# A change to a kernel

A Trainium2 kernel in raw Bass. Each change is traced through the code before it is run; then its result is given, and at the end why.

## The inputs

The reference program's inputs, by name, type and shape:

~~~text
x: float32 [32, 256, 128]
L0_tok_filt: float32 [8, 128]
L0_tok_W_k: float32 [1024, 64]
L0_tok_b_k: float32 [64]
L0_attn_Wq: float32 [64, 64]
L0_attn_bq: float32 [64]
L0_attn_Wk: float32 [64, 64]
L0_attn_bk: float32 [64]
L0_attn_Wv: float32 [64, 64]
L0_attn_bv: float32 [64]
L0_attn_Wo: float32 [64, 64]
L0_attn_bo: float32 [64]
L0_ffn_Wg: float32 [64, 8]
L0_ffn_bg: float32 [8]
L0_ffn_bias: float32 [8]
L0_ffn_W1: float32 [8, 64, 128]
L0_ffn_b1: float32 [8, 128]
L0_ffn_W2: float32 [8, 128, 64]
L0_ffn_b2: float32 [8, 64]
~~~

## The kernel

This version passes the check below. Parts that the changes do not touch are left out, as marked.

~~~python
from contextlib import ExitStack
import numpy as np
import concourse.bass as bass
from concourse import mybir
F32 = mybir.dt.float32
F32R = mybir.dt.float32r
U32 = mybir.dt.uint32
ALU = mybir.AluOpType
ACT = mybir.ActivationFunctionType
AX = mybir.AxisListType
SEQS, LEN, DIN = 32, 256, 128
TAPS, D = 8, 64
WIN = LEN - TAPS
HALF = WIN // 2
PAIR = 2
GROUPS = SEQS // PAIR
TOK = PAIR * WIN
EXPERTS, HID = 8, 128
EPAIRS = EXPERTS // 2
CHUNKS = 2 * PAIR
# ... lines 21 to 24 left out
HTAPS = TAPS // 2
SPAN = WIN + HTAPS
C_BTOK, C_BQ, C_BK, C_BO, C_B1, C_B2, C_FILT, C_BV = 0, 1, 2, 3, 4, 12, 16, 24
NCOLS = 25
# ... lines 29 to 32 left out
def audio_tower(nc, xt, wtok, cols, const, wqk, wv, wot, rows, bdg, w1, w2, out, weights_dram):
    ctx = ExitStack()
    with ctx:
# ... lines 36 to 45 left out
        col = sb("col", [128, NCOLS])
# ... lines 47 to 60 left out
        wg_sb = sb("wg_sb", [128, 2 * EXPERTS])
        w1_sb = sb("w1_sb", [128, EXPERTS, HID])
        w1_hi = sb("w1_hi", [128, EXPERTS, HID], F32R)
        w1_lo = sb("w1_lo", [128, EXPERTS, HID], F32R)
# ... lines 65 to 69 left out
        x_sb = [sb(f"x{i}", [128, PAIR, LEN]) for i in range(2)]
        x_hi = sb("x_hi", [128, PAIR, LEN], F32R)
        x_lo = sb("x_lo", [128, PAIR, LEN], F32R)
        late = sb("late", [D, PAIR, WIN])
        hsum = sb("hsum", [128, WIN])
        h = [sb(f"h{i}", [128, WIN]) for i in range(2)]
        h2 = [sb(f"h2_{i}", [128, WIN]) for i in range(2)]
# ... lines 77 to 79 left out
        xn = sb("xn", [128, WIN])
        xn2 = sb("xn2", [128, WIN])
        ts = sb("ts", [128, TOK], F32R)
        xs = [sb(f"xs{i}", [128, TOK], F32R) for i in range(2)]
        qs = sb("qs", [128, TOK], F32R)
        kk = sb("kk", [128, 2, TOK], F32R)
# ... lines 86 to 95 left out
        top = sb("top", [128, CHUNKS, 8])
# ... lines 97 to 99 left out
        dlt = sb("dlt", [128, CHUNKS])
        eg = sb("eg", [128, CHUNKS])
# ... lines 102 to 108 left out
        cw = sb("cw", [128, EXPERTS, CHUNKS])
        ct_sb = sb("ct_sb", [CHUNKS * EXPERTS, HALF])
        cb = sb("cb", [128, EPAIRS, TOK])
        hid = [sb(f"hid{i}", [128, TOK]) for i in range(4)]
        acc = [sb(f"acc{i}", [128, TOK]) for i in range(2)]
        total = sb("total", [128, TOK])
        bank_h = [bank("bank_h0"), bank("bank_h1")]
        bank_y = [bank("bank_y0"), bank("bank_y1")]
        bank_s = [bank("bank_s0"), bank("bank_s1")]
        bank_a = bank("bank_a")
        bank_b = bank("bank_b")
# ... lines 120 to 122 left out
        par_moe = sem("par_moe")
# ... lines 124 to 126 left out
        set_dve = sem("set_dve")
        set_pe = sem("set_pe")
        passed = sem("passed")
        x_in = [sem("x_in0"), sem("x_in1")]
        o_out = [sem("o_out0"), sem("o_out1")]
        xh_ready = sem("xh_ready")
        xl_ready = sem("xl_ready")
        conv_done = sem("conv_done")
        late_ready = sem("late_ready")
        hsum_ready = sem("hsum_ready")
        h_ready = sem("h_ready")
# ... lines 138 to 142 left out
        xn_ready = sem("xn_ready")
        xn2_ready = sem("xn2_ready")
        thi = sem("thi")
        tlo = sem("tlo")
        xhi = sem("xhi")
        xlo = sem("xlo")
        qk_done = sem("qk_done")
        qkh_ready = sem("qkh_ready")
        qkl_ready = sem("qkl_ready")
        k_copied = sem("k_copied")
# ... lines 153 to 163 left out
        pt_ready = sem("pt_ready")
        pv_done = sem("pv_done")
        h2_ready = sem("h2_ready")
        gate_done = sem("gate_done")
        topk = sem("topk")
        dlt_ready = sem("dlt_ready")
        eg_ready = sem("eg_ready")
        ct_done = sem("ct_done")
        ct_ready = sem("ct_ready")
        cb_in = [sem("cb_in0"), sem("cb_in1")]
        ct_stored = sem("ct_stored")
        l1_done = sem("l1_done")
        hid_ready = [sem("hid_even"), sem("hid_odd")]
        y_done = sem("y_done")
        acc_ready = sem("acc_ready")
        sum_ready = sem("sum_ready")
        fin_done = sem("fin_done")
        out_ready = sem("out_ready")
        WARMUP = 12
# ... lines 183 to 199 stand in the diff
                                     ALU.subtract)
        def add(eng, m, p):
            eng.wait_ge(acc_ready, 4 * m + p + 1)
            if p == 1:
                after(eng, fin_done, m)
                eng.tensor_tensor(total[:, :], acc[0][:, :], acc[1][:, :], ALU.add).then_inc(sum_ready, 1)
            else:
                eng.wait_ge(sum_ready, 3 * m + p - 1)
                eng.tensor_tensor(total[:, :], total[:, :], acc[p % 2][:, :], ALU.add).then_inc(sum_ready, 1)
        block = ctx.enter_context(nc.Block())
        @block.sync
        def _(sp):
            sp.dma_start(wtok_sb[:, :, :], wtok).then_inc(par_conv, 16)
            sp.dma_start(cst[:, :], const).then_inc(par_const, 16)
# ... lines 214 to 216 left out
            for dst, src in ((w1_sb[0:D, :, :], w1), (w1_sb[D:128, :, :], w1), (w2_sb[:, :, :], w2),
                             (wg_sb[:, :], bdg)):
                sp.dma_start(dst, src).then_inc(par_moe, 16)
            def store_weights(m):
                hold(sp, ct_ready, m + 1)
                for half in range(2):
                    after_hold(sp, cb_in[half], 32 * m)
                sp.dma_start(weights_dram.rearrange("e (j t) -> (e j) t", j=CHUNKS),
                             ct_sb[:, :]).then_inc(ct_stored, 16)
            def spread(m, half):
                if half == 0:
                    hold(sp, ct_stored, 16 * m + 16)
                    after_hold(sp, acc_ready, 4 * m)
                for s in range(2):
# ... lines 231 to 254 stand in the diff
        @block.gpsimd
        def _(pool):
            pool.memset(eps[:, :], EPS).then_inc(set_pool, 1)
            def scale(n, b):
                pool.wait_ge(rm_ready, 2 * n + b + 1)
# ... lines 260 to 278 stand in the diff
            act.add_instruction(mybir.InstLoadActFuncSet(
                name=nc.get_next_instruction_name(), engine=mybir.EngineType.Activation, ins=[], outs=[],
                act_func_set_id=EXP_LN_SET))
            act.dma_start(col[:, :], cols).then_inc(par_conv, 16)
            act.dma_start(x_sb[0][:, :, :], xt[0]).then_inc(x_in[0], 16)
            def exps(n, b):
                act.wait_ge(nmax_ready, 2 * n + b + 1)
                after(act, pt_done, 2 * n + b - 1)
                after(act, rs_ready, 2 * n + b - 1)
                for i in range(2):
                    last = act.activation(p_sb[b][0:HALF, i, :], bank_s[b][0:HALF, i * WIN:(i + 1) * WIN], ACT.Exp,
                                          bias=nmax[0:HALF, b, i:i + 1], accum_out=psum_p[0:HALF, b, i:i + 1])
                last.then_inc(ex_ready, 1)
            def relu(m, e):
                p, s = e // 2, e % 2
                act.wait_ge(l1_done, 8 * m + e + 1)
                after(act, y_done, 4 * m + p - 1)
                act.activation(hid[2 * (p % 2) + s][:, :], bank_h[s][:, 0:TOK], ACT.Relu,
                               bias=col[:, C_B1 + e:C_B1 + e + 1]).then_inc(hid_ready[s], 1)
            def square(g, which, src):
# ... lines 299 to 307 stand in the diff
            def high_parts(dst, src):
                act.activation(dst[0:D, 0:WIN], src[0:D, :], ACT.Copy)
                return act.activation(dst[D:128, WIN:TOK], src[D:128, :], ACT.Copy)
            def turned(n, b):
                act.wait_ge(pt_done, 2 * n + b + 1)
                after(act, pv_done, n)
                act.activation(pt_sb[b][0:HALF, :, :], bank_s[b][0:HALF, 0:TOK].rearrange("p (a b) -> p a b", a=2),
                               ACT.Copy).then_inc(pt_ready, 1)
            def later_taps(c):
                act.wait_ge(conv_done, c + 1)
                after(act, hsum_ready, c)
# ... lines 319 to 386 stand in the diff
            dve.memset(warm[:, :], 0.0).then_inc(warm_ready, 1)
            dve.wait_ge(par_conv, 16 * N_CONV)
            dve.tensor_tensor(wconv[:, :, :, :], wtok_sb[:, :, :].rearrange("p (s f) k -> p f s k", s=2),
                              col[:, C_FILT:C_FILT + TAPS].rearrange("p (s f) -> p f s", s=2).unsqueeze(3)
                              .to_broadcast([128, HTAPS, 2, D]), ALU.mult).then_inc(set_conv, 1)
# ... lines 392 to 395 left out
            dve.tensor_tensor(wconv_lo[:, :, :], wide_w, wconv_hi[:, :, :].bitcast(F32),
                              ALU.subtract).then_inc(set_conv, 1)
            def attention_parameters():
# ... lines 399 to 414 left out
                dve.tensor_copy(bval[:, PAIR * D:VCOLS], row[:, R_QK0:R_QK0 + 4]).then_inc(set_dve, 1)
            def value_weights():
                dve.wait_ge(set_pe, 1)
                for b in range(PAIR):
                    rows_b = slice(b * D, b * D + D)
                    dve.tensor_copy(wval[rows_b, b * D:b * D + D], bank_y[0][rows_b, 0:D])
                    last = dve.tensor_copy(bval[:, b * D:b * D + D], bank_y[0][:, D:2 * D])
                last.then_inc(set_dve, 1)
            def expert_parameters():
                dve.wait_ge(par_moe, 16 * N_MOE)
                dve.tensor_copy(w1_hi[:, :, :], w1_sb[:, :, :]).then_inc(set_dve, 1)
# ... lines 426 to 437 stand in the diff
                after(dve, sum_ready, 3 * m + (-1, 0, 1, 1)[p])
                dve.scalar_tensor_tensor(out=acc[p % 2][:, :], in0=bank_y[p % 2][:, 0:TOK],
                                         scalar=col[:, C_B2 + p:C_B2 + p + 1], in1=cb[:, p, :], op0=ALU.add,
                                         op1=ALU.mult).then_inc(acc_ready, 1)
            def rowmax(n, b):
                dve.wait_ge(sc_done, 2 * n + b + 1)
                after(dve, ex_ready, 2 * n + b - 1)
                dve.tensor_reduce(nmax[0:HALF, b, :], bank_s[b][0:HALF, 0:TOK].rearrange("p (a b) -> p a b", a=2),
                                  AX.X, ALU.max, negate=True).then_inc(nmax_ready, 1)
            def recip(n, b):
                dve.wait_ge(ex_ready, 2 * n + b + 1)
                after(dve, p_ready, 2 * n + b - 1)
                dve.reciprocal(rsum[0:HALF, b, :], psum_p[0:HALF, b, :]).then_inc(rs_ready, 1)
                dve.wait_ge(rs_ready, 2 * n + b + 1)
                dve.wait_ge(mask_ready, n + 1)
                dve.tensor_tensor(rmask[0:HALF, b, :], rsum[0:HALF, b, :], mask[0:HALF, :, b],
                                  ALU.mult).then_inc(rm_ready, 1)
            T = slice(0, HALF)
# ... lines 456 to 459 left out
            def seen(m, k):
                dve.wait_ge(topk, TOPK * m + k)
            def logits(m):
                dve.wait_ge(gate_done, m + 1)
                dve.tensor_tensor(lg[T, :, :].rearrange("p (b i) e -> p i b e", b=PAIR),
                                  bank_s[0][T, 0:CHUNKS * EXPERTS].rearrange("p (i b e) -> p i b e", i=2, b=PAIR),
                                  gbias[T, :].rearrange("p (i b e) -> p i b e", i=2, b=PAIR), ALU.add).then_inc(topk, 1)
            def largest(m):
                hold(dve, topk, TOPK * m + 1)
                for j in range(CHUNKS):
                    last = dve.max(top[T, j, :], lg[T, j, :])
                last.then_inc(topk, 1)
            def difference(m):
# ... lines 473 to 478 stand in the diff
            def denominator(m):
                seen(m, 3)
                dve.tensor_copy(topf[T, :, :], topi[T, :, 0:2]).then_inc(topk, 1)
                dve.wait_ge(eg_ready, m + 1)
                dve.tensor_scalar(den[T, :], eg[T, :], 1.0, None, ALU.add).then_inc(topk, 1)
            def one_hot(m):
                iota = by_chunk(row[T, R_IOTA:R_IOTA + 32])
                seen(m, 5)
                dve.reciprocal(gw1[T, :], den[T, :]).then_inc(topk, 1)
                dve.tensor_tensor(oh1[T, :, :], iota, wide(topf[T, :, 0]), ALU.is_equal)
                dve.tensor_tensor(oh2[T, :, :], iota, wide(topf[T, :, 1]), ALU.is_equal).then_inc(topk, 1)
            def weights(m):
                seen(m, 6)
                dve.tensor_tensor(gw2[T, :], eg[T, :], gw1[T, :], ALU.mult).then_inc(topk, 1)
                seen(m, 7)
                dve.tensor_tensor(cw1[T, :, :], oh1[T, :, :], wide(gw1[T, :]), ALU.mult)
            def second_weight(m):
                seen(m, 8)
                dve.tensor_tensor(cw2[T, :, :], oh2[T, :, :], wide(gw2[T, :]), ALU.mult).then_inc(topk, 1)
            def both_weights(m):
                seen(m, 9)
                after(dve, ct_done, m)
                dve.tensor_tensor(cw[T, :, :].rearrange("p e j -> p j e"), cw1[T, :, :], cw2[T, :, :],
                                  ALU.add).then_inc(topk, 1)
            def both_taps(c):
                dve.wait_ge(late_ready, c + 1)
                after(dve, h_ready, c)
                for b in range(PAIR):
                    last = dve.tensor_tensor(hsum[b * D:b * D + D, :], bank_a[0:D, b * SPAN:b * SPAN + WIN],
                                             late[:, b, :], ALU.add)
                last.then_inc(hsum_ready, 1)
# ... lines 510 to 516 stand in the diff
                after(dve, tlo, c)
                dve.tensor_tensor(xn[:, :], bank_b[:, 0:WIN], rstd[0][:, :], ALU.mult).then_inc(xn_ready, 1)
            def normalise_2(n):
                dve.wait_ge(rsd[1], n + 1)
                after(dve, gate_done, n)
                after(dve, xlo, n)
                dve.tensor_tensor(xn2[:, :], bank_s[0][:, 0:WIN], rstd[1][:, :], ALU.mult).then_inc(xn2_ready, 1)
            def keep_values(c):
                dve.wait_ge(v_done, c + 1)
                after(dve, pv_done, c)
                dve.tensor_tensor(v_sb[0:HALF, :, :],
                                  bank_s[1][0:HALF, 0:2 * VCOLS].rearrange("p (a b) -> p a b", a=2),
                                  bval[0:HALF, :].unsqueeze(1).to_broadcast([HALF, 2, VCOLS]),
                                  ALU.add).then_inc(v_ready, 1)
            def low_queries(c):
                dve.wait_ge(qkh_ready, c + 1)
                dve.scalar_tensor_tensor(out=qs[D:128, :], in0=bank_b[0:D, 0:TOK], scalar=bqk[0:D, :],
                                         in1=qs[0:D, :].bitcast(F32), op0=ALU.add,
                                         op1=ALU.subtract).then_inc(qkl_ready, 1)
            def low_keys(c):
                dve.wait_ge(qkh_ready, c + 1)
                dve.scalar_tensor_tensor(out=kk[D:128, 1, :], in0=bank_b[D:128, 0:TOK], scalar=bqk[D:128, :],
                                         in1=kk[D:128, 0, :].bitcast(F32), op0=ALU.add,
                                         op1=ALU.subtract).then_inc(qkl_ready, 1)
            def masks(c):
                dve.wait_ge(v_ready, c + 1)
                dve.tensor_scalar(kmask[0:HALF, :, :], v_sb[0:HALF, :, 130:132], 0.0, None,
                                  ALU.not_equal).then_inc(kmask_ready, 1)
                dve.wait_ge(kmask_ready, c + 1)
# ... lines 546 to 623 stand in the diff
                for k in steps:
                    w, x, j = passes[k]
# ... lines 626 to 633 stand in the diff
                    last = pe.matmul(bank_a[:, 0:PAIR * SPAN].rearrange("p (a b) -> p a b", a=PAIR), w[:, j, :],
                                     x[:, :, j:j + SPAN], start=(k == 0), stop=(k == len(passes) - 1))
                if len(passes) - 1 in steps:
                    last.then_inc(conv_done, 1)
            def scores(n, b):
                pe.wait_ge(k_copied, 16 * n + 16)
                pe.wait_ge(qkl_ready, 2 * n + 2)
# ... lines 641 to 644 left out
                for i in range(2):
                    for part in range(2):
                        last = pe.matmul(bank_s[b][0:HALF, i * WIN:(i + 1) * WIN],
                                         qs[:, b * WIN + i * HALF:b * WIN + (i + 1) * HALF],
                                         kk[:, part, b * WIN:(b + 1) * WIN], start=(part == 0), stop=(part == 1))
                last.then_inc(sc_done, 1)
            def turn_p(n, b):
                pe.wait_ge(p_ready, 2 * n + b + 1)
                for j in range(2):
                    for i in range(2):
                        at = j * WIN + i * HALF
                        last = pe.transpose(bank_s[b][0:HALF, at:at + HALF],
                                            p_sb[b][0:HALF, i, j * HALF:(j + 1) * HALF], ident[0:HALF, 0:HALF])
# ... lines 658 to 674 stand in the diff
                pe.wait_ge(hid_ready[1], 4 * m + p + 1)
                after(pe, acc_ready, 4 * m + p - 1)
                for s in range(2):
                    last = pe.matmul(bank_y[p % 2][s * D:s * D + D, 0:TOK], w2_sb[:, 2 * p + s, :],
                                     hid[2 * (p % 2) + s][:, :], start=True, stop=True)
                last.then_inc(y_done, 1)
            def centre(g, which, dst, src):
                pe.matmul(dst[:, 0:WIN], center, src[:, :], start=True, stop=True).then_inc(cen[which], 1)
            def variance(g, which, dst):
                pe.wait_ge(sqr[which], g + 1)
                pe.matmul(dst[:, WIN:2 * WIN], meanof, sq[which][:, :], start=True, stop=True).then_inc(var[which], 1)
            def parameter_products():
                pe.wait_ge(par_attn, 16 * N_ATTN)
                pe.wait_ge(set_dve, 3)
                for b in range(PAIR):
                    pe.matmul(bank_y[0][b * D:b * D + D, 0:D], wv_sb[:, :], wot_sb[:, :], start=True, stop=True)
                pe.matmul(bank_y[0][:, D:2 * D], bv_wide[:, :], wot_sb[:, :], start=True, stop=True).then_inc(set_pe, 1)
            pe.wait_ge(warm_ready, 1)
            for _ in range(WARMUP):
                pe.matmul(bank_h[0][:, 0:128], warm[:, :], warm[:, :], start=True, stop=True)
# ... lines 695 to 711 stand in the diff
                    for b in range(PAIR):
                        last = pe.matmul(bank_s[0][b * D:b * D + D, 0:WIN], v_sb[0:HALF, j, b * D:b * D + D],
                                         pt_sb[b][0:HALF, j, :], start=(j == 0), stop=(j == 1))
                last.then_inc(pv_done, 1)
# ... lines 716 to 725 stand in the diff
                after(pe, out_ready, c - 2)
                for i in range(2):
# ... lines 728 to 803 stand in the diff
    same = (half[:, None] == half[None, :]).astype(np.float32)
    eye = np.eye(128, dtype=np.float32)
    return np.concatenate([eye, eye - same / D, same / D, np.tile(np.eye(D, dtype=np.float32), (2, 1))],
                          axis=1).astype(np.float32)
# ... lines 808 to 849 left out
    weights_dram = nc.dram_tensor("weights", [EXPERTS, TOK], F32).ap()
# ... lines 851 to 853 left out
~~~

## The check

Each version is built for the chip and then run in the instruction-level simulator with its race detector on. The run must end, and the outputs must be finite and agree with the reference within bounds. A version can fail by a data race, a semaphore race, a deadlock, NaN or inf, wrong values, a read of memory that it has not written, or a refusal by the build. The simulator fills memory that was never written with NaN and refuses most reads of bytes that still belong to an earlier tile.

## Change 1, to the kernel above

~~~diff
--- before.py
+++ after.py
@@ -183,17 +183,19 @@
         N_CONV, N_ATTN, N_MOE = 2, 5, 4
         TOPK = 10
         def after(eng, s, value):
-            if not isinstance(value, int) or value > 0:
+            if value > 0:
                 eng.wait_ge(s, value)
         def hold(eng, s, value):
             eng.wait_ge(s, value)
             eng.sem_inc(passed, 1)
         def after_hold(eng, s, value):
-            if not isinstance(value, int) or value > 0:
+            if value > 0:
                 hold(eng, s, value)
+        def live(g):
+            return 0 <= g < GROUPS
         def run(iteration):
-            for t in range(-2, GROUPS + 2):
-                iteration(t, t % 2, t + 2 < GROUPS, -1 <= t < GROUPS - 1, 0 <= t < GROUPS, 1 <= t <= GROUPS, t >= 2)
+            for t in range(-1, GROUPS + 4):
+                iteration(t)
         def low_parts(eng, dst, src):
             eng.tensor_tensor(dst[D:128, 0:WIN], src[0:D, :], dst[0:D, 0:WIN].bitcast(F32), ALU.subtract)
             return eng.tensor_tensor(dst[0:D, WIN:TOK], src[D:128, :], dst[D:128, WIN:TOK].bitcast(F32),
@@ -231,24 +233,30 @@
                     src = weights_dram.rearrange("(p s) t -> s p t", s=2)[s:s + 1, 2 * half:2 * half + 2, :]
                     sp.dma_start(cb[s * D:s * D + D, 2 * half:2 * half + 2, :],
                                  src.to_broadcast([D, 2, TOK])).then_inc(cb_in[half], 16)
-            def iteration(t, odd, d_, c_, n_, m_, f_):
-                d, c, m, f = t + 2, t + 1, t - 1, t - 2
-                if d_:
-                    after_hold(sp, xh_ready, d - 1)
-                    after_hold(sp, xl_ready, d - 1)
-                    if not (isinstance(t, int) and d == 0):
-                        sp.dma_start(x_sb[odd][:, :, :], xt[d]).then_inc(x_in[odd], 16)
-                if m_:
+            def load(d):
+                after_hold(sp, xh_ready, d - 1)
+                after_hold(sp, xl_ready, d - 1)
+                sp.dma_start(x_sb[d % 2][:, :, :], xt[d]).then_inc(x_in[d % 2], 16)
+            def copy_keys(n):
+                hold(sp, qkl_ready, 2 * n + 2)
+                sp.dma_start(kk[0:D, :, :].bitcast(F32), kk[D:128, :, :].bitcast(F32)).then_inc(k_copied, 16)
+            def store(f):
+                hold(sp, out_ready, f + 1)
+                sp.dma_start(out[f], h2[f % 2][:, :]).then_inc(o_out[f % 2], 16)
+            def iteration(t):
+                c, m, f = t - 1, t - 3, t - 4
+                if live(f):
+                    spread(f, 1)
+                if live(t + 1):
+                    if t + 1 > 0:
+                        load(t + 1)
+                if live(m):
                     store_weights(m)
-                if f_:
-                    hold(sp, out_ready, f + 1)
-                    sp.dma_start(out[f], h2[odd][:, :]).then_inc(o_out[odd], 16)
-                if m_:
                     spread(m, 0)
-                    spread(m, 1)
-                if c_:
-                    hold(sp, qkl_ready, 2 * c + 2)
-                    sp.dma_start(kk[0:D, :, :].bitcast(F32), kk[D:128, :, :].bitcast(F32)).then_inc(k_copied, 16)
+                if live(f):
+                    store(f)
+                if live(c):
+                    copy_keys(c)
             run(iteration)
             for i in range(2):
                 sp.wait_ge(o_out[i], 16 * GROUPS // 2)
@@ -260,19 +268,21 @@
                 pool.tensor_tensor(p_sb[b][0:HALF, :, :], p_sb[b][0:HALF, :, :],
                                    rmask[0:HALF, b, :].unsqueeze(2).to_broadcast([HALF, 2, WIN]),
                                    ALU.mult).then_inc(p_ready, 1)
-            def iteration(t, odd, d_, c_, n_, m_, f_):
-                d, n, m, f = t + 2, t, t - 1, t - 2
-                if f_:
-                    add(pool, f, 2)
-                if n_:
+            def low_inputs(d):
+                pool.wait_ge(xh_ready, d + 1)
+                pool.tensor_tensor(x_lo[:, :, :], x_sb[d % 2][:, :, :], x_hi[:, :, :].bitcast(F32),
+                                   ALU.subtract).then_inc(xl_ready, 1)
+            def iteration(t):
+                n, f = t - 2, t - 4
+                if live(f):
+                    add(pool, f, 1)
+                if live(n):
                     scale(n, 0)
                     scale(n, 1)
-                if d_:
-                    pool.wait_ge(xh_ready, d + 1)
-                    pool.tensor_tensor(x_lo[:, :, :], x_sb[odd][:, :, :], x_hi[:, :, :].bitcast(F32),
-                                       ALU.subtract).then_inc(xl_ready, 1)
-                if m_:
-                    add(pool, m, 1)
+                if live(f):
+                    add(pool, f, 2)
+                if live(t + 1):
+                    low_inputs(t + 1)
             run(iteration)
         @block.scalar
         def _(act):
@@ -299,9 +309,10 @@
                 act.wait_ge(cen[which], g + 1)
                 after(act, var[which], g)
                 act.activation(sq[which][:, :], src[:, 0:WIN], ACT.Square).then_inc(sqr[which], 1)
-            def rsqrt(g, which, src, used):
+            def log_variance(g, which, src):
                 act.wait_ge(var[which], g + 1)
                 act.activation(lnv[which][:, :], src[:, WIN:2 * WIN], ACT.Ln, bias=eps[:, :]).then_inc(lnd[which], 1)
+            def inverse_deviation(g, which, used):
                 act.wait_ge(lnd[which], g + 1)
                 after(act, used, g)
                 act.activation(rstd[which][:, :], lnv[which][:, :], ACT.Exp, scale=-0.5).then_inc(rsd[which], 1)
@@ -319,68 +330,84 @@
                 act.activation(late[:, :, :],
                                bank_a[D:128, 0:PAIR * SPAN].rearrange("p (a b) -> p a b", a=PAIR)[:, :, HTAPS:SPAN],
                                ACT.Identity, bias=col[D:128, C_BTOK:C_BTOK + 1]).then_inc(late_ready, 1)
-            def high_queries_keys(c):
+            def high_queries(c):
                 act.wait_ge(qk_done, c + 1)
                 after(act, sc_done, 2 * c)
                 act.activation(qs[0:D, :], bank_b[0:D, 0:TOK], ACT.Identity, bias=bqk[0:D, :])
+            def high_keys(c):
                 act.activation(kk[D:128, 0, :], bank_b[D:128, 0:TOK], ACT.Identity,
                                bias=bqk[D:128, :]).then_inc(qkh_ready, 1)
             act.wait_ge(par_conv, 16 * N_CONV)
             act.wait_ge(set_pool, 1)
-            def iteration(t, odd, d_, c_, n_, m_, f_):
-                d, c, n, m = t + 2, t + 1, t, t - 1
-                if m_:
+            def high_inputs(d):
+                act.wait_ge(x_in[d % 2], 8 * (d - d % 2) + 16)
+                after(act, conv_done, d)
+                act.activation(x_hi[:, :, :], x_sb[d % 2][:, :, :], ACT.Copy).then_inc(xh_ready, 1)
+            def high_tokens(c):
+                act.wait_ge(xn_ready, c + 1)
+                after(act, qk_done, c)
+                high_parts(ts, xn).then_inc(thi, 1)
+            def high_tokens_2(n):
+                act.wait_ge(xn2_ready, n + 1)
+                after(act, l1_done, 8 * (n - 1))
+                high_parts(xs[n % 2], xn2).then_inc(xhi, 1)
+            def rectify(d):
+                act.wait_ge(hsum_ready, d + 1)
+                after(act, h2_ready, d - 1)
+                act.activation(h[d % 2][:, :], hsum[:, :], ACT.Relu).then_inc(h_ready, 1)
+            def gate_exp(n):
+                act.wait_ge(dlt_ready, n + 1)
+                act.activation(eg[0:HALF, :], dlt[0:HALF, :], ACT.Exp).then_inc(eg_ready, 1)
+            def iteration(t):
+                d, c, n, m, f = t, t - 1, t - 2, t - 3, t - 4
+                if live(n):
+                    exps(n, 0)
+                if live(f):
+                    relu(f, 7)
+                if live(n):
+                    exps(n, 1)
+                if live(c):
+                    high_tokens(c)
+                if live(d):
+                    later_taps(d)
+                if live(m):
+                    relu(m, 0)
                     relu(m, 1)
-                if n_:
-                    exps(n, 1)
-                if m_:
-                    relu(m, 2)
-                    relu(m, 3)
-                if c_:
-                    rsqrt(c, 0, bank_b, xn_ready)
-                if d_:
-                    act.wait_ge(x_in[odd], 8 * (d - odd) + 16)
-                    after(act, conv_done, d)
-                    act.activation(x_hi[:, :, :], x_sb[odd][:, :, :], ACT.Copy).then_inc(xh_ready, 1)
-                if c_:
-                    act.wait_ge(xn_ready, c + 1)
-                    after(act, qk_done, c)
-                    high_parts(ts, xn).then_inc(thi, 1)
-                if n_:
+                if live(n):
                     turned(n, 0)
                     turned(n, 1)
-                if m_:
+                if live(d + 1):
+                    high_inputs(d + 1)
+                if live(m):
+                    relu(m, 2)
+                if live(c):
+                    high_queries(c)
+                if live(m):
+                    relu(m, 3)
+                if live(c):
+                    high_keys(c)
+                if live(n):
+                    square(n, 1, bank_s[0])
+                if live(m):
                     relu(m, 4)
-                if c_:
-                    high_queries_keys(c)
-                if n_:
-                    square(n, 1, bank_s[0])
-                if m_:
+                if live(d):
+                    rectify(d)
+                if live(n):
+                    log_variance(n, 1, bank_s[0])
+                    inverse_deviation(n, 1, xn2_ready)
+                if live(d):
+                    square(d, 0, bank_b)
+                if live(m):
                     relu(m, 5)
-                if n_:
-                    rsqrt(n, 1, bank_s[0], xn2_ready)
-                if d_:
-                    later_taps(d)
-                if n_:
-                    act.wait_ge(xn2_ready, n + 1)
-                    after(act, l1_done, 8 * (n - 1))
-                    high_parts(xs[odd], xn2).then_inc(xhi, 1)
-                if m_:
                     relu(m, 6)
-                if d_:
-                    act.wait_ge(hsum_ready, d + 1)
-                    after(act, h2_ready, d - 1)
-                    act.activation(h[odd][:, :], hsum[:, :], ACT.Relu).then_inc(h_ready, 1)
-                if m_:
-                    relu(m, 7)
-                if n_:
-                    act.wait_ge(dlt_ready, n + 1)
-                    act.activation(eg[0:HALF, :], dlt[0:HALF, :], ACT.Exp).then_inc(eg_ready, 1)
-                    relu(n, 0)
-                if d_:
-                    square(d, 0, bank_b)
-                if c_:
-                    exps(c, 0)
+                if live(n):
+                    high_tokens_2(n)
+                if live(d):
+                    log_variance(d, 0, bank_b)
+                if live(n):
+                    gate_exp(n)
+                if live(d):
+                    inverse_deviation(d, 0, xn_ready)
             run(iteration)
         @block.vector
         def _(dve):
@@ -426,12 +453,6 @@
                 dve.wait_ge(set_dve, 5)
                 dve.tensor_tensor(w1_lo[:, :, :], w1_sb[:, :, :], w1_hi[:, :, :].bitcast(F32),
                                   ALU.subtract).then_inc(set_dve, 1)
-            def relu(m, e):
-                p, s = e // 2, e % 2
-                dve.wait_ge(l1_done, 8 * m + e + 1)
-                after(dve, y_done, 4 * m + p - 1)
-                dve.tensor_scalar(hid[2 * (p % 2) + s][:, :], bank_h[s][:, 0:TOK],
-                                  col[:, C_B1 + e:C_B1 + e + 1], 0.0, ALU.add, ALU.max).then_inc(hid_ready[s], 1)
             def weigh(m, p):
                 dve.wait_ge(y_done, 4 * m + p + 1)
                 dve.wait_ge(cb_in[p // 2], 32 * m + 32)
@@ -473,6 +494,7 @@
                 seen(m, 2)
                 dve.tensor_tensor(dlt[T, :], top[T, :, 1], top[T, :, 0], ALU.subtract).then_inc(dlt_ready, 1)
             def indices(m):
+                seen(m, 2)
                 for j in range(CHUNKS):
                     last = dve.max_index(topi[T, j, :], top[T, j, :], lg[T, j, :])
                 last.then_inc(topk, 1)
@@ -510,7 +532,7 @@
             def keep_weights(m):
                 dve.wait_ge(ct_done, m + 1)
                 after(dve, ct_stored, 16 * m)
-                dve.tensor_copy(ct_sb[:, :], bank_a[0:CHUNKS * EXPERTS, WIN:WIN + HALF]).then_inc(ct_ready, 1)
+                dve.tensor_copy(ct_sb[:, :], bank_b[0:CHUNKS * EXPERTS, 0:HALF]).then_inc(ct_ready, 1)
             def normalise(c):
                 dve.wait_ge(rsd[0], c + 1)
                 after(dve, v_done, c)
@@ -546,78 +568,84 @@
                 dve.scalar_tensor_tensor(out=mask[0:HALF, :, :], in0=v_sb[0:HALF, :, 128:130], scalar=0.0,
                                          in1=kmask[0:HALF, :, :], op0=ALU.not_equal,
                                          op1=ALU.mult).then_inc(mask_ready, 1)
-            def iteration(t, odd, d_, c_, n_, m_, f_):
-                d, c, n, m, f = t + 2, t + 1, t, t - 1, t - 2
-                if f_:
+            def low_tokens(c):
+                dve.wait_ge(thi, c + 1)
+                low_parts(dve, ts, xn).then_inc(tlo, 1)
+            def low_tokens_2(n):
+                dve.wait_ge(xhi, n + 1)
+                low_parts(dve, xs[n % 2], xn2).then_inc(xlo, 1)
+            def residual(n):
+                dve.wait_ge(pv_done, n + 1)
+                after(dve, o_out[n % 2], 8 * (n - n % 2))
+                dve.scalar_tensor_tensor(out=h2[n % 2][:, :], in0=bank_s[0][:, 0:WIN], scalar=col[:, C_BO:C_BO + 1],
+                                         in1=h[n % 2][:, :], op0=ALU.add, op1=ALU.add).then_inc(h2_ready, 1)
+            def final(f):
+                dve.wait_ge(fin_done, f + 1)
+                dve.tensor_tensor(h2[f % 2][:, :], bank_s[1][:, 0:WIN], h2[f % 2][:, :], ALU.add).then_inc(out_ready, 1)
+            def iteration(t):
+                d, c, n, m, f = t, t - 1, t - 2, t - 3, t - 4
+                if live(c):
+                    normalise(c)
+                if live(m):
+                    one_hot(m)
+                if live(n):
+                    rowmax(n, 1)
+                if live(m):
+                    weights(m)
+                    second_weight(m)
+                if live(n):
+                    recip(n, 0)
+                if live(m):
+                    both_weights(m)
+                    low_tokens_2(m)
+                if live(n):
+                    recip(n, 1)
+                if live(m):
+                    keep_weights(m)
+                if live(f):
                     weigh(f, 2)
-                if m_:
-                    keep_weights(m)
-                if f_:
                     weigh(f, 3)
-                if n_:
-                    recip(n, 1)
-                if f_:
+                if live(c):
+                    low_tokens(c)
+                    if c == 0:
+                        value_weights()
+                if live(f):
                     add(dve, f, 3)
-                if c_:
-                    normalise(c)
-                if f_:
-                    dve.wait_ge(fin_done, f + 1)
-                    dve.tensor_tensor(h2[odd][:, :], bank_s[1][:, 0:WIN], h2[odd][:, :], ALU.add).then_inc(out_ready, 1)
-                if c_:
-                    dve.wait_ge(thi, c + 1)
-                    low_parts(dve, ts, xn).then_inc(tlo, 1)
-                    if isinstance(t, int) and c == 0:
-                        value_weights()
-                if n_:
-                    dve.wait_ge(pv_done, n + 1)
-                    after(dve, o_out[odd], 8 * (n - odd))
-                    dve.scalar_tensor_tensor(out=h2[odd][:, :], in0=bank_s[0][:, 0:WIN], scalar=col[:, C_BO:C_BO + 1],
-                                             in1=h[odd][:, :], op0=ALU.add, op1=ALU.add).then_inc(h2_ready, 1)
-                if c_:
+                    final(f)
+                if live(d):
+                    both_taps(d)
+                    if d == 0:
+                        attention_parameters()
+                if live(n):
+                    residual(n)
+                if live(c):
                     low_queries(c)
                     low_keys(c)
-                    if isinstance(t, int) and c == 0:
+                    if c == 0:
                         expert_parameters()
-                if m_:
+                if live(m):
                     weigh(m, 0)
+                if live(c):
+                    keep_values(c)
+                    masks(c)
+                if live(n):
+                    normalise_2(n)
+                if live(m):
                     weigh(m, 1)
-                if c_:
-                    keep_values(c)
-                if n_:
-                    normalise_2(n)
-                if c_:
-                    masks(c)
-                if d_:
-                    both_taps(d)
-                    if isinstance(t, int) and d == 0:
-                        attention_parameters()
-                if n_:
+                if live(n):
                     logits(n)
-                    dve.wait_ge(xhi, n + 1)
-                    low_parts(dve, xs[odd], xn2).then_inc(xlo, 1)
                     largest(n)
                     difference(n)
                     indices(n)
-                if c_:
+                if live(c):
                     rowmax(c, 0)
-                if n_:
+                if live(n):
                     denominator(n)
-                if n_:
-                    one_hot(n)
-                if c_:
-                    rowmax(c, 1)
-                if n_:
-                    weights(n)
-                    second_weight(n)
-                if c_:
-                    recip(c, 0)
-                if n_:
-                    both_weights(n)
             run(iteration)
         @block.tensor
         def _(pe):
             def bounded(groups):
-                return min(groups, GROUPS) if isinstance(groups, int) else groups
+                return min(groups, GROUPS)
             def conv(c, steps):
                 passes = [(w, x, j) for w, x in ((wconv_hi, x_hi), (wconv_lo, x_hi), (wconv_hi, x_lo))
                           for j in range(HTAPS)]
@@ -626,8 +654,7 @@
                     if k == 0:
                         pe.wait_ge(xh_ready, c + 1)
                         after(pe, hsum_ready, c)
-                        after(pe, ct_ready, c - 2)
-                    if isinstance(c, int) and c == 0 and k == HTAPS:
+                    if c == 0 and k == HTAPS:
                         pe.wait_ge(set_conv, 3)
                     if k == 2 * HTAPS:
                         pe.wait_ge(xl_ready, c + 1)
@@ -658,17 +685,19 @@
                 last.then_inc(pt_done, 1)
             def turn_weights(m):
                 pe.wait_ge(topk, TOPK * m + TOPK)
-                pe.wait_ge(hsum_ready, bounded(m + 3))
+                pe.wait_ge(xn_ready, bounded(m + 3))
+                if m + 2 >= GROUPS:
+                    pe.wait_ge(qkl_ready, 2 * GROUPS)
                 after(pe, ct_ready, m)
-                pe.transpose(bank_a[0:CHUNKS * EXPERTS, WIN:WIN + HALF], cw[0:HALF, :, :].rearrange("p e j -> p (e j)"),
+                pe.transpose(bank_b[0:CHUNKS * EXPERTS, 0:HALF], cw[0:HALF, :, :].rearrange("p e j -> p (e j)"),
                              ident[0:HALF, 0:HALF]).then_inc(ct_done, 1)
-            def hidden(m, par, e):
+            def hidden(m, e):
                 if e == 0:
                     pe.wait_ge(xhi, m + 1)
                     pe.wait_ge(xlo, m + 1)
                 after(pe, hid_ready[e % 2], 4 * m + e // 2)
-                pe.matmul(bank_h[e % 2][:, 0:TOK], w1_hi[:, e, :], xs[par][:, :], start=True, stop=False)
-                pe.matmul(bank_h[e % 2][:, 0:TOK], w1_lo[:, e, :], xs[par][:, :], start=False,
+                pe.matmul(bank_h[e % 2][:, 0:TOK], w1_hi[:, e, :], xs[m % 2][:, :], start=True, stop=False)
+                pe.matmul(bank_h[e % 2][:, 0:TOK], w1_lo[:, e, :], xs[m % 2][:, :], start=False,
                           stop=True).then_inc(l1_done, 1)
             def expert_out(m, p):
                 pe.wait_ge(hid_ready[0], 4 * m + p + 1)
@@ -695,17 +724,19 @@
             pe.wait_ge(set_conv, 2)
             def fold_halves(f):
                 pe.wait_ge(sum_ready, 3 * f + 3)
-                pe.wait_ge(pt_ready, bounded(f + 3) * 2)
+                pe.wait_ge(pt_ready, 2 * bounded(f + 3))
+                if f + 2 >= GROUPS:
+                    pe.wait_ge(out_ready, f)
                 for b in range(PAIR):
                     last = pe.matmul(bank_s[1][b * D:b * D + D, 0:WIN], fold, total[:, b * WIN:(b + 1) * WIN],
                                      start=True, stop=True)
                 last.then_inc(fin_done, 1)
-            def first_centre(c, par):
-                if isinstance(c, int) and c == 0:
+            def first_centre(c):
+                if c == 0:
                     pe.wait_ge(par_const, 16)
                 pe.wait_ge(h_ready, c + 1)
                 after(pe, qkl_ready, 2 * c)
-                centre(c, 0, bank_b, h[par])
+                centre(c, 0, bank_b, h[c % 2])
             def attend(n):
                 pe.wait_ge(pt_ready, 2 * n + 2)
                 for j in range(2):
@@ -716,10 +747,11 @@
             def queries_keys(c):
                 pe.wait_ge(thi, c + 1)
                 pe.wait_ge(tlo, c + 1)
+                after(pe, ct_ready, c - 1)
                 pe.matmul(bank_b[:, 0:TOK], wqk_hi[:, :], ts[:, :], start=True, stop=False)
                 pe.matmul(bank_b[:, 0:TOK], wqk_lo[:, :], ts[:, :], start=False, stop=True).then_inc(qk_done, 1)
             def values(c):
-                if isinstance(c, int) and c == 0:
+                if c == 0:
                     pe.wait_ge(set_dve, 4)
                 pe.wait_ge(xn_ready, c + 1)
                 after(pe, pt_ready, 2 * c)
@@ -728,76 +760,77 @@
                     last = pe.matmul(bank_s[1][0:HALF, i * VCOLS:(i + 1) * VCOLS], xn[:, i * HALF:(i + 1) * HALF],
                                      wval[:, :], start=True, stop=True)
                 last.then_inc(v_done, 1)
-            def iteration(t, odd, d_, c_, n_, m_, f_):
-                d, c, n, m, f = t + 2, t + 1, t, t - 1, t - 2
-                even = 1 - odd
-                if c_:
-                    first_centre(c, even)
-                if n_:
+            def gate(m):
+                pe.wait_ge(xn2_ready, m + 1)
+                if m == 0:
+                    pe.wait_ge(par_moe, 16 * N_MOE)
+                    pe.wait_ge(set_dve, 6)
+                for i in range(2):
+                    last = pe.matmul(bank_s[0][0:HALF, i * 16:i * 16 + 16], xn2[:, i * HALF:(i + 1) * HALF],
+                                     wg_sb[:, :], start=True, stop=True)
+                last.then_inc(gate_done, 1)
+            def second_centre(n):
+                pe.wait_ge(h2_ready, n + 1)
+                centre(n, 1, bank_s[0], h2[n % 2])
+            def iteration(t):
+                d, c, n, m, f = t, t - 1, t - 2, t - 3, t - 4
+                if live(d):
+                    conv(d, range(0, 2))
+                if live(n):
+                    values(n)
+                if live(m):
+                    variance(m, 1, bank_s[0])
+                if live(f):
+                    hidden(f, 5)
+                if live(c):
+                    first_centre(c)
+                if live(f):
+                    hidden(f, 6)
+                if live(d):
+                    conv(d, range(2, 4))
+                if live(m):
+                    gate(m)
+                if live(c):
+                    variance(c, 0, bank_b)
+                if live(d):
+                    conv(d, range(4, 6))
+                if live(n):
+                    scores(n, 0)
+                if live(f):
+                    hidden(f, 7)
+                if live(d):
+                    conv(d, range(6, 8))
+                if live(n):
                     scores(n, 1)
-                if m_:
-                    hidden(m, even, 1)
-                if f_:
+                if live(d):
+                    conv(d, range(8, 12))
+                if live(f):
                     expert_out(f, 2)
                     expert_out(f, 3)
-                if c_:
-                    variance(c, 0, bank_b)
-                if m_:
-                    hidden(m, even, 2)
-                    hidden(m, even, 3)
+                if live(m):
                     turn_weights(m)
-                if n_:
+                    hidden(m, 0)
+                    hidden(m, 1)
+                if live(n):
                     turn_p(n, 0)
                     turn_p(n, 1)
-                if m_:
-                    expert_out(m, 0)
-                    expert_out(m, 1)
-                if n_:
-                    attend(n)
-                if f_:
-                    fold_halves(f)
-                if m_:
-                    hidden(m, even, 4)
-                if d_:
-                    conv(d, range(0, 2))
-                if c_:
+                if live(m):
+                    hidden(m, 2)
+                    hidden(m, 3)
+                if live(c):
                     if c == 0:
                         parameter_products()
                     queries_keys(c)
-                if d_:
-                    conv(d, range(2, 4))
-                if n_:
-                    pe.wait_ge(h2_ready, n + 1)
-                    centre(n, 1, bank_s[0], h2[odd])
-                if m_:
-                    hidden(m, even, 5)
-                if d_:
-                    conv(d, range(4, 8))
-                if n_:
-                    variance(n, 1, bank_s[0])
-                if d_:
-                    conv(d, range(8, 10))
-                if c_:
-                    values(c)
-                if m_:
-                    hidden(m, even, 6)
-                if d_:
-                    conv(d, range(10, 12))
-                if n_:
-                    pe.wait_ge(xn2_ready, n + 1)
-                    if n == 0:
-                        pe.wait_ge(par_moe, 16 * N_MOE)
-                        pe.wait_ge(set_dve, 6)
-                    for i in range(2):
-                        last = pe.matmul(bank_s[0][0:HALF, i * 16:i * 16 + 16], xn2[:, i * HALF:(i + 1) * HALF],
-                                         wg_sb[:, :], start=True, stop=True)
-                    last.then_inc(gate_done, 1)
-                if m_:
-                    hidden(m, even, 7)
-                if c_:
-                    scores(c, 0)
-                if n_:
-                    hidden(n, odd, 0)
+                if live(f):
+                    fold_halves(f)
+                if live(n):
+                    attend(n)
+                if live(m):
+                    expert_out(m, 0)
+                    expert_out(m, 1)
+                    hidden(m, 4)
+                if live(n):
+                    second_centre(n)
             run(iteration)
 def constants():
     half = np.arange(128) // D
~~~

### Trace

**1. The hunks, in order.**
- Helpers: integer-only `after`; new `live`; `run` covers t = -1..19 (GROUPS = 16).
- SP: `spread(f, 1)` moves one iteration after `spread(m, 0)`; `load`, `store`, `copy_keys` become functions (x_sb, h2, kk, cb, weights_dram).
- Pool: both adds now for f; `low_inputs(t + 1)`.
- ACT: `rsqrt` and the query/key step are split; new order; all relus on ACT.
- DVE: `relu` removed; extra `seen(m, 2)`; `keep_weights` reads bank_b; new order.
- PE: conv drops its ct_ready wait; `turn_weights` writes bank_b with waits on xn_ready and qkl_ready; `fold_halves` adds out_ready; `queries_keys` adds ct_ready; new order.

Stages at trip t: d=t, c=t-1, n=t-2, m=t-3, f=t-4.

**2. Trip range and first trips.** t=-1 runs only `high_inputs(0)` and `low_inputs(0)`; x_sb[0] comes from the ACT DMA. SP skips load 0, and t=0 loads 1. `x_in[d % 2]` targets are 16, 16, 32, matching one 16 per load. At t=19, f=15, the last stage. SP ends on 128 per o_out, which is eight stores each. No group is dropped.

**3. Does turn_weights destroy bank_b data?** The PE order is `first_centre(c)`, `variance(c,0)`, `turn_weights(m)`, `queries_keys(c)`. `pe.wait_ge(xn_ready, bounded(m + 3))` waits for t, so `normalise(c)` has read its centre; it follows rsd[0], hence `square` and `log_variance` have also finished. At t=17, m=14, c is dead: the added `qkl_ready` of 32 covers the last readers of queries and keys. For m=15, `after(pe, ct_ready, m)` covers the preceding copy.

**4. Is the transposed block read before it is overwritten?** `after(pe, ct_ready, c - 1)` needs m+1, which is `keep_weights(m)`. At t=3 that is 1; at t=16, 14. `first_centre(c)` then waits for qkl_ready 2c. The Trainium skill's PSUM page requires ordering by bank and quadrant, including reads against reads; these semaphores supply it. Each new accumulation starts afresh after the transpose, so cleared written-bits lose no open group.

**5. Bank_a after losing its ct_ready wait.** Only conv writes it now. `after(pe, hsum_ready, c)` closes on both readers, since `both_taps` waits late_ready.

**6. Bank_s[1].** `fold_halves(f)` waits pt_ready 2(f+3)=2(n+1), so both turns of n are read. The next `values(n+1)` waits out_ready (n+1)-2=f+1, so `final(f)` is done. In the tail, fold 14 waits out_ready 14 and fold 15 waits 15. Values, `keep_values` and scores share the bank too; part of the scores wait is among left-out lines 641 to 644.

**7. Bank_s[0].** The sequence is scores(n,0), turn, attend, second centre, then at t+1 variance, gate and scores(n+1,0). p_ready, pt_ready, h2_ready, sqr and xn2_ready separate the first handovers. Logits(n) against scores(n+1,0) rests on the same left-out lines; the group distance is as before: gate(n) precedes scores(n+1,0) and logits(n) precedes rowmax(n+1,0) in both versions.

**8. Does the delayed second spread race?** `spread(m,0)` waits acc_ready 4m, so every read of group m-1 from cb is over before `spread(m,1)`. It reads weights_dram; at that trip SP issues it before `store_weights(m+1)`, which waits cb_in[0] and cb_in[1] of 32(m+1). Two DMAs add 32 per half, so that is completion, not issue order.

**9. Single-buffer reuse.**
- x_hi: conv_done d, and conv waits xl_ready, so Pool's read is included; x_lo inherits this through xh_ready.
- xn: v_done and tlo. xn2: gate_done n and xlo n, with `low_tokens_2(m)` earlier in that DVE trip.
- xs: l1_done 8(n-1), so group n-2 has all eight hidden products.
- h: h2_ready d-1 is residual(d-2). h2: o_out 16 for n=2 is store 0.
- eg: gate_exp(n+1) waits dlt_ready, whose `seen` 10(n+1)+2 includes gw2's increment of n.

**10. topk count.** Logits 1, largest 2, indices 3, topf 4, den 5, gw1 6, oh2 7, gw2 8, cw2 9, cw 10: TOPK agrees. All increments are DVE's. `seen(m, 2)` in `indices` is met by `largest`.

**11. Relu and acc counts.** ACT does relu(f,7), then relu(m,0..6), so each hid_ready counts in expert order. relu(m,4) needs y_done 4m+1, expert_out(m,0). expert_out(f,2) needs acc_ready 4f+1, from the previous trip. sum_ready goes Pool, Pool, DVE: the DVE add waits 3f+2, and Pool's next add waits fin_done, so the increments are ordered.

**12. Could the cross-trip waits cycle?** DVE trip T waits in `keep_values(c)` for values(c), PE trip T+1. PE reaches it after conv(T+1,0:2), needing xh_ready T+2 (ACT `high_inputs`, earlier) and hsum_ready T+1 (DVE `both_taps`, earlier). ACT T `log_variance(n,1)` waits for PE T+1's variance(n), just after values; its square precedes. ACT `square(d,0)` needs first_centre(T), behind hidden(m,5), which needs relu(m,3), already passed. hidden(m,6) needs relu(m,4), also passed. PE's gate(n) needs normalise_2(n), DVE T, after keep_values. `log_variance(d,0)` then precedes gate_exp, and DVE's denominator is last. No edge returns.

**13. The same question inside one trip.** PE's turn_weights needs both_weights, behind rowmax(n,1) and recip(n,0); scores(n,1) and exps(n,0) are earlier. turn_p needs Pool's scale, before add(f,2). final(f) needs fold, behind queries_keys(c), whose low_tokens(c) precedes final on DVE. residual(n) needs store(f-2 slots later, i.e. n-2=f), which SP reaches after spread(m,0); that needs weigh(f,3) and keep_weights(m), both earlier on DVE. Closed.

**14. Setup.** At t=0 attention_parameters brings set_dve to 3; at t=1 PE's parameter_products feeds value_weights (4), then the expert parameters give 5 and 6. values(0) waits 4 at t=2; gate(0) waits 6 at t=3, before hidden(0,0). ACT's bqk read follows qk_done, behind that set_dve 3. The body of attention_parameters is left out; its producers are unmoved.

**15. Build rules.** No new allocation; the transpose output is 32×124 fp32 in one bank at partition 0, and DVE may read PSUM. No removed helper is still called.

**16. Forecast.** No fault was found. The riskiest new access is the transpose into bank_b between the normaliser's read and the query product; `pe.wait_ge(xn_ready, bounded(m + 3))` and `after(pe, ct_ready, c - 1)` close it, with qkl_ready in the tail. The remaining doubt is the unseen scores wait and a missed cycle. A pass is expected.

Verdict before the run: it passes the check (chance of passing: 86 in 100).

### Result

The version passed the check.

## Why change 1 passed

A near version failed with a data race:

~~~text
RaceCondition: Single-core race (core 0)
READ(top) without proper synchronization with prior op WRITE(top) which is DVE instruction #56, but this READ is only synchronized with DVE instructions through #55.
Prior Instruction I-2010 : DVE Max out=[dt.float32@top_set:[[32, 124], [1, 8]]] in=[dt.float32@lg_set:[[32, 124], [1, 8]]] 
Current Instruction I-2014 : DVE MaxIndex out=[dt.uint32@topi_set:[[32, 124], [1, 8]]] in=[dt.float32@top_set:[[32, 124], [1, 8]], dt.float32@lg_set:[[32, 124], [1, 8]]] 
~~~

From that version to this one (the hunks that bear on the fault; 14 others are left out):

~~~diff
--- before.py
+++ after.py
@@ -489,4 +495,5 @@
                 dve.tensor_tensor(dlt[T, :], top[T, :, 1], top[T, :, 0], ALU.subtract).then_inc(dlt_ready, 1)
             def indices(m):
+                seen(m, 2)
                 for j in range(CHUNKS):
                     last = dve.max_index(topi[T, j, :], top[T, j, :], lg[T, j, :])
@@ -609,30 +626,20 @@
                 if live(m):
                     weigh(m, 0)
+                if live(c):
+                    keep_values(c)
+                    masks(c)
+                if live(n):
+                    normalise_2(n)
+                if live(m):
                     weigh(m, 1)
-                if live(c):
-                    keep_values(c)
-                if live(n):
-                    normalise_2(n)
-                if live(c):
-                    masks(c)
                 if live(n):
                     logits(n)
                     largest(n)
+                    difference(n)
                     indices(n)
                 if live(c):
                     rowmax(c, 0)
                 if live(n):
-                    difference(n)
-                    low_tokens_2(n)
                     denominator(n)
-                if live(c):
-                    rowmax(c, 1)
-                if live(n):
-                    one_hot(n)
-                if live(c):
-                    recip(c, 0)
-                if live(n):
-                    weights(n)
-                    second_weight(n)
             run(iteration)
         @block.tensor
~~~

The place that the near version broke is the Vector queue around `largest`, `difference` and `indices`. `indices` reads `top[T, j, :]`, which `largest` has just written on the same engine.

In the near version `indices(n)` directly followed `largest(n)`. It had no `seen`, and `difference`, with its `seen(m, 2)`, came later. The message reports I-2014, a MaxIndex, reading `top` while synchronized only through DVE instruction #55; the write, I-2010, a Max, is #56.

Two of the printed edits bear on this pair. `difference(n)` again stands between `largest(n)` and `indices(n)`, and `indices` gains its own `seen(m, 2)`, which waits for `TOPK * m + 2`, the increment on the last Max. Either wait orders the pair. In the kernel before this change, only the one in `difference` did.

The deciding rule is the message's: a read must be synchronized with the earlier write, also on one engine. The Trainium skill's Vector engine page agrees that the pipeline flush does not make a same-engine read after write safe. It adds that one intervening instruction removed the measured staleness. Each Max and its MaxIndex have three others between them, so harm on a chip is unclear and not run.

The move of the weights block to bank_b is held by `pe.wait_ge(xn_ready, bounded(m + 3))` and `after(pe, ct_ready, c - 1)`, with `pe.wait_ge(qkl_ready, 2 * GROUPS)` for the last two groups.

The trace in hindsight. The forecast was right. Step 10 touched the near version's point: it found that `seen(m, 2)` in `indices` is met by `largest`. It checked this as a count and did not say which read of `top` the wait protects; step 16 named bank_b as the riskiest access instead.

Steps 6 and 7 leaned on the left-out lines of `scores`, and step 14 on the left-out body of `attention_parameters`. The pass settles, in the simulator, step 16's doubts about the unseen scores wait and a missed cycle.

To carry over. When instructions on one Vector queue are reordered, check each read of a value the same engine has just written for a semaphore wait that still stands between them, including one formerly supplied by a neighbouring function such as `difference`.
